# A change to a kernel

A Trainium2 kernel in raw Bass. Each change is traced through the code before it is run; then its result is given, and at the end why.

## The inputs

The reference program's inputs, by name, type and shape:

~~~text
L0_attn_x: float32 [8, 512, 128]
L0_attn_w_q: float32 [128, 1024]
L0_attn_w_kv: float32 [128, 2048]
L0_attn_w_out: float32 [1024, 128]
L0_attn_b_out: float32 [128]
L0_attn_sort_w: float32 [1, 12, 128, 64]
L0_ffn_attn_nw: float32 [128]
L0_ffn_attn_nb: float32 [128]
L0_ffn_wg: float32 [128, 8]
L0_ffn_inter_w: float32 [8, 128, 512]
L0_ffn_inter_b: float32 [8, 512]
L0_ffn_output_w: float32 [8, 512, 128]
L0_ffn_output_b: float32 [8, 128]
L0_ffn_res_inter_w: float32 [128, 512]
L0_ffn_res_inter_b: float32 [512]
L0_ffn_res_output_w: float32 [512, 128]
L0_ffn_res_output_b: float32 [128]
L0_ffn_res_coef: float32 [128, 2]
~~~

## The kernel

This version passes the check below. Parts that the changes do not touch are left out, as marked.

~~~python
from contextlib import ExitStack
import concourse.bass as bass
from concourse import mybir
F32 = mybir.dt.float32
BF16 = mybir.dt.bfloat16
I32 = mybir.dt.int32
ALU = mybir.AluOpType
ACT = mybir.ActivationFunctionType
AX_X = mybir.AxisListType.X
P = 128
TILES = 32
D = 128
DH = 64
HEADS = 16
LOCAL_HEADS = 4
SORT_HEADS = HEADS - LOCAL_HEADS
BUCKETS = 64
W = 8
SEQ = BUCKETS * W
TURNS = 4
TOK = 2 * SEQ
# ... lines 22 to 30 stand in the diff
OUT_OF_SEQUENCE = -1.0e30
def view(t, part, nparts, offset, dims):
    row = t.shape[1]
    return bass.AP(tensor=t, offset=part * row + offset, ap=[[row, nparts]] + dims)
def layer_norm_steps(nc, link, x, stats, small, n, eps, var_ready, wait_root):
    for t in range(n):
        last = nc.vector.bn_stats(stats[:, 6 * t:6 * t + 6], x(t))
    link(last)
    st = stats[:, 0:6 * n].rearrange("p (t s) -> p s t", s=6)
    mean, rstd, a, b, v = (small[:, i * TILES:i * TILES + n] for i in range(5))
    nc.vector.tensor_tensor(a, st[:, 1, :], st[:, 4, :], ALU.add)
    nc.vector.tensor_tensor(b, st[:, 1, :], st[:, 4, :], ALU.subtract)
    link(nc.vector.tensor_tensor(v, st[:, 2, :], st[:, 5, :], ALU.add))
    nc.vector.tensor_scalar(mean, a, 0.5, None, ALU.mult)
    nc.vector.tensor_scalar(v, v, 1.0 / D, eps, ALU.mult, ALU.add)
    link(nc.vector.tensor_tensor(b, b, b, ALU.mult))
    nc.vector.scalar_tensor_tensor(v, b, 0.25, v, ALU.mult, ALU.add).then_inc(var_ready, 1)
    wait_root()
    link(nc.vector.reciprocal(rstd, a))
    link(nc.vector.tensor_tensor(b, rstd, rstd, ALU.mult))
    link(nc.vector.tensor_tensor(b, b, v, ALU.mult))
    link(nc.vector.tensor_scalar(b, b, -0.5, 1.5, ALU.mult, ALU.add))
    link(nc.vector.tensor_tensor(rstd, rstd, b, ALU.mult))
def evacuations():
# ... lines 55 to 65 left out
    for i in range(UNITS + 4):
        if i % 4 == 0 and i < UNITS:
# ... lines 68 to 76 left out
def attention_block(nc, ctx, x_sb, A):
    def sb(name, cols, dt=F32):
        return ctx.enter_context(nc.sbuf_tensor(name, [P, cols], dt))
    def psum(name, cols):
        return ctx.enter_context(nc.psum_tensor(name, [P, cols], F32))
    def sem(name):
        return ctx.enter_context(nc.semaphore(name))
    JOBS, COUNT = evacuations()
    NJOBS = len(JOBS)
    AFTER_PROLOGUE = 1
    w_qkv = sb("w_qkv", 3 * 1024)
    w_out = sb("w_out", 8 * D)
    sort_w = sb("sort_w", SORT_HEADS * BUCKETS)
    bias_out = sb("bias_out", D)
# ... lines 91 to 97 stand in the diff
    k_nat = sb("k_nat", W * 256)
    v_re = sb("v_re", W * 256)
    feats_t = v_re
# ... lines 101 to 117 stand in the diff
    p_wide = sb("p_wide", GROUPS * P)
    stat = sb("stat", 64)
    rstat = sb("rstat", 3 * 16)
    bn = sb("bn", 6 * TILES)
    ln_small = sb("ln_small", 5 * TILES)
    xn_nat = vals[0]
# ... lines 124 to 130 stand in the diff
    consts_ready = sem("consts_ready")
    zeros_ready = sem("zeros_ready")
    pool_chain = sem("pool_chain")
    var_ready = sem("var_ready")
    root_ready = sem("root_ready")
    xn_ready = sem("xn_ready")
    xt_full = sem("xt_full")
    xt_done = sem("xt_done")
    xsum_ready = sem("xsum_ready")
    x_biased = sem("x_biased")
    cur_ready = sem("cur_ready")
    dve_chain = sem("dve_chain")
    r_link = sem("r_link")
    work_full = sem("work_full")
    work_act = sem("work_act")
    work_dve = sem("work_dve")
    r_exped = sem("r_exped")
    r_ready = sem("r_ready")
    own_loaded = sem("own_loaded")
    mixed_loaded = sem("mixed_loaded")
# ... lines 151 to 163 stand in the diff
    e_full = sem("e_full")
    e_done = sem("e_done")
    o_full = sem("o_full")
    o_done = sem("o_done")
    x_flat = x_sb
    xg = x_sb[:, :].rearrange("p (t d) -> p t d", d=D)
    def full(eng, it, name):
        eng.wait_ge(work_full, it * NJOBS + (JOBS[name][0] + 1))
    def emptied(eng, it, name):
        _, who, k = JOBS[name]
        s = work_act if who == "act" else work_dve
        eng.wait_ge(s, it * COUNT[who] + (AFTER_PROLOGUE + k + 1))
    def bank(name, cols=512):
        b = JOBS[name][0] % 2
        return b * 512
# ... lines 179 to 182 left out
    def _(sp):
# ... lines 184 to 188 left out
        sp.dma_start(sort_w[:, :].rearrange("p (h v) -> p h v", h=SORT_HEADS),
# ... lines 190 to 194 left out
        with sp.Fori(0, TURNS) as it:
            for c in range(CHUNKS):
                emptied(sp, it, ("v", c, 3))
                if c == 0:
                    for b in range(2):
                        for g in range(GROUPS):
                            lo = 1 if g == 0 else 0
                            hi = 9 if g == GROUPS - 1 else 10
                            src = BUCKETS * b + GROUPS * g - 1
                            sp.dma_start(view(vals_loc, lo * W, (hi - lo) * W, (b * GROUPS + g) * 256, [[1, 256]]),
                                         view(v_nat, src + lo, hi - lo, 0, [[256, W], [1, 256]])).then_inc(loc_loaded, 16)
                    continue
                dst = vals[(c - 1) % 2]
                for g in range(16):
                    sp.dma_start(view(dst, 0, 64, g * 256, [[1, 256]]),
                                 view(v_nat, 8 * g, 8, 0, [[256, W], [1, 256]])).then_inc(own_loaded, 16)
                emptied(sp, it, ("vr", c, 3))
                for g in range(16):
                    sp.dma_start(view(dst, 64, 64, g * 256, [[1, 256]]),
                                 view(v_re, 8 * g, 8, 0, [[256, W], [1, 256]])).then_inc(mixed_loaded, 16)
    @block.gpsimd
    def _(pool):
        done = [0]
        def link(ins):
            done[0] += 1
            ins.then_inc(pool_chain, 1)
            pool.wait_ge(pool_chain, done[0])
        nc.gpsimd.memset(ident[:, :], 0.0)
        nc.gpsimd.memset(mask_sort[:, :], 1.0)
# ... lines 224 to 241 stand in the diff
                                         base=55, pattern=[[0, W]], channel_multiplier=-1))
        nc.gpsimd.memset(vals_loc[:, :], 0.0).then_inc(zeros_ready, 1)
        pool.wait_ge(zeros_ready, 1)
        nc.gpsimd.memset(stat[:, :], 0.0).then_inc(consts_ready, 1)
        pool.wait_ge(xt_done, 2)
        nc.gpsimd.tensor_copy(xn_cur[:, :], xn_t[:, 0:TOK]).then_inc(cur_ready, 1)
        pool.wait_ge(xn_ready, 8)
        pool.wait_ge(w_loaded, 80)
# ... lines 250 to 258 stand in the diff
            act.wait_ge(var_ready, i + 1)
            nc.scalar.activation(ln_small[:, 2 * TILES:2 * TILES + 16], ln_small[:, 4 * TILES:4 * TILES + 16],
                                 ACT.Sqrt).then_inc(root_ready, 1)
        for n in range(prologue_jobs):
            act.wait_ge(xt_full, n + 1)
            nc.scalar.copy(xn_t[:, n * 512:n * 512 + 512],
                           work[:, (n % 2) * 512:(n % 2) * 512 + 512]).then_inc(xt_done, 1)
        act.sem_inc(work_act, AFTER_PROLOGUE)
        with act.Fori(0, TURNS) as it:
            def empty(name, dst, src):
                full(act, it, name)
                nc.scalar.copy(dst, src).then_inc(work_act, 1)
            def chunk(c):
                for n in range(4):
                    w = bank(("v", c, n))
                    empty(("v", c, n), v_nat[:, n * 512:n * 512 + 512], work[:, w:w + 512])
                for n in range(4):
                    pp, b = divmod(n, 2)
                    w = bank(("k", c, n))
                    if c == 0:
                        o = (pp * 2 + b) * PAD + W
                        empty(("k", c, n), keys_loc[:, o:o + SEQ], work[:, w:w + 512])
                    else:
                        empty(("k", c, n), k_t[:, n * 512:n * 512 + 512], work[:, w:w + 512])
                if c:
                    w = bank(("rt", c))
# ... lines 285 to 291 stand in the diff
                        empty(("kn", c, n), k_nat[:, n * 512:n * 512 + 512], work[:, w:w + 512])
                    act.wait_ge(keys_copied, it * 3 + c)
                    for n in range(4):
                        w = bank(("vr", c, n))
                        empty(("vr", c, n), view(v_re, 0, P, n * 64, [[256, W], [1, 64]]),
                              work[:, w:w + 512].rearrange("p (t d) -> p t d", t=W))
                    for n in range(4):
                        pp, half = divmod(n, 2)
                        w = bank(("kr", c, n))
                        empty(("kr", c, n), view(keys_t, 0, P, pp * 16 * P + 64 + half * 4, [[1, 4], [P, 16], [8, 8]]),
                              work[:, w:w + 512].rearrange("p (t g u) -> p t g u", t=4, g=16))
            for g in range(3):
# ... lines 304 to 328 stand in the diff
                    if u % 4 == 0 and c:
                        full(act, it, ("out", c - 1, 1))
                    act.wait_ge(o_full, it * UNITS + (u + 1))
                    nc.scalar.copy(att_t[:, pp * TOK + b * SEQ:pp * TOK + (b + 1) * SEQ], ps_o[:, :]).then_inc(o_done, 1)
    @block.vector
    def _(dve):
        done = [0]
        def link(ins):
            done[0] += 1
            ins.then_inc(dve_chain, 1)
            dve.wait_ge(dve_chain, done[0])
        for i in range(2):
            dve.wait_ge(x_loaded[i], 16)
            layer_norm_steps(nc, link, lambda t: xg[:, 16 * i + t, :], bn, ln_small, 16, 1e-5,
                             var_ready, lambda: dve.wait_ge(root_ready, i + 1))
            for t in range(16):
                T = 16 * i + t
                ins = nc.vector.tensor_scalar(xn_nat[:, T * D:T * D + D], xg[:, T, :], ln_small[:, t:t + 1],
                                              ln_small[:, TILES + t:TILES + t + 1], ALU.subtract, ALU.mult)
                if t % 4 == 3:
# ... lines 349 to 358 stand in the diff
            rmax, rsum, rinv = (rstat[:, 16 * k:16 * k + SORT_HEADS] for k in range(3))
            lw = [work[:, bank(("logits", g)):bank(("logits", g)) + (8, 4)[g] * 64].rearrange(
                "p (h v) -> p h v", v=BUCKETS) for g in range(2)]
            hs = [(0, 8), (8, 12)]
            R_LINKS = 4
# ... lines 364 to 372 stand in the diff
            rlink(0, nc.vector.tensor_reduce(rmax[:, 8:12], lw[1], AX_X, ALU.max))
            rlink(1, nc.vector.tensor_scalar(rmax, rmax, 0.0, None, ALU.max))
            for g, (a, b) in enumerate(hs):
                nc.vector.scalar_tensor_tensor(
# ... lines 377 to 403 stand in the diff
                        full(dve, it, ("out", c, n))
# ... lines 405 to 443 stand in the diff
        for n in range(prologue_jobs):
            pe.wait_ge(xn_ready, n + 1)
            if n >= 2:
                pe.wait_ge(xt_done, n - 1)
            for t in range(4):
                T = 4 * n + t
                last = nc.tensor.transpose(work[:, (n % 2) * 512 + t * P:(n % 2) * 512 + t * P + P],
                                           xn_nat[:, T * D:T * D + D], ident[:, :])
            last.then_inc(xt_full, 1)
        pe.wait_ge(xt_done, prologue_jobs)
        pe.wait_ge(w_loaded, 80)
        with pe.Fori(0, TURNS) as it:
            def free_bank(name):
# ... lines 457 to 459 left out
                else:
                    pe.wait_ge(work_dve, it * COUNT["dve"] + AFTER_PROLOGUE)
            def chunk(c):
                if c == 0:
                    pe.wait_ge(cur_ready, it + 1)
                for n in range(4):
                    free_bank(("v", c, n))
                    w = bank(("v", c, n))
                    for h in range(2):
                        last = nc.tensor.matmul(work[:, w + h * 256:w + h * 256 + 256],
                                                view(xn_cur, 0, P, 2 * n + h, [[W, P]]),
                                                w_qkv[:, 2048 + c * 256:2048 + c * 256 + 256], start=True, stop=True)
                    last.then_inc(work_full, 1)
                def project(name, part):
                    for n in range(4):
                        free_bank((name, c, n))
                        w = bank((name, c, n))
                        pp, b = divmod(n, 2)
                        o = part * 1024 + (2 * c + pp) * P
                        nc.tensor.matmul(work[:, w:w + 512], w_qkv[:, o:o + P], xn_cur[:, b * SEQ:(b + 1) * SEQ],
                                         start=True, stop=True).then_inc(work_full, 1)
                project("k", 1)
                if c:
                    if c == 1:
                        pe.wait_ge(r_ready, it * 2 + 2)
                    free_bank(("rt", c))
                    w = bank(("rt", c))
                    for h in range(4):
                        hh = 4 * (c - 1) + h
                        last = nc.tensor.transpose(work[:, w + h * P:w + h * P + P], r_blk[:, hh * P:hh * P + P], ident[:, :])
                    last.then_inc(work_full, 1)
# ... lines 491 to 494 left out
                for n in range(4):
                    free_bank(("kn", c, n))
                    w = bank(("kn", c, n))
                    for t in range(2):
                        for pp in range(2):
                            last = nc.tensor.transpose(work[:, w + t * 256 + pp * P:w + t * 256 + pp * P + P],
                                                       view(k_t, 0, P, pp * TOK + 2 * n + t, [[W, P]]),
                                                       ident[:, :])
                    last.then_inc(work_full, 1)
                emptied(pe, it, ("rt", c))
                for h in range(4):
                    free_bank(("vr", c, h))
                    w = bank(("vr", c, h))
                    nc.tensor.matmul(work[:, w:w + 512], r_t[:, h * P:h * P + P],
                                     view(v_nat, 0, P, h * 64, [[256, W], [1, 64]]),
                                     start=True, stop=True).then_inc(work_full, 1)
                emptied(pe, it, ("kn", c, 3))
                for n in range(4):
                    pp, half = divmod(n, 2)
                    free_bank(("kr", c, n))
                    w = bank(("kr", c, n))
                    for t in range(4):
                        for j in range(2):
                            h = 2 * pp + j
                            o = (4 * half + t) * 256 + h * 64
                            last = nc.tensor.matmul(work[64 * j:64 * j + 64, w + t * P:w + t * P + P],
                                                    k_nat[:, o:o + 64], r_t[:, h * P:h * P + P], start=True, stop=True)
                    last.then_inc(work_full, 1)
            pe.wait_ge(xsum_ready, it + 1)
            for g in range(3):
                free_bank(("feats", g))
                w = bank(("feats", g))
                for h in range(4):
                    for part in range(2):
                        o = part * 1024 + (LOCAL_HEADS + 4 * g + h) * 64
                        last = nc.tensor.matmul(work[64 * part:64 * part + 64, w + h * P:w + h * P + P],
                                                w_qkv[:, o:o + 64], xsum_cur[:, :], start=True, stop=True)
                last.then_inc(work_full, 1)
            for g in range(2):
                free_bank(("logits", g))
                emptied(pe, it, ("feats", 1 + g))
                w = bank(("logits", g))
                for h in range((8, 4)[g]):
                    hh = 8 * g + h
                    last = nc.tensor.matmul(work[:, w + h * 64:w + h * 64 + 64], feats_t[:, hh * P:hh * P + P],
                                            sort_w[:, hh * 64:hh * 64 + 64], start=True, stop=True)
                last.then_inc(work_full, 1)
            for i in range(UNITS + 4):
                if i % 4 == 0 and i < UNITS:
                    chunk(i // 4)
                if i < UNITS:
                    c, pp, b = i // 4, i // 2 % 2, i % 2
                    if i % 4 == 0:
                        emptied(pe, it, ("kr", c, 3) if c else ("q", c, 3))
                        if c:
                            pe.wait_ge(keys_copied, it * 3 + c)
# ... lines 551 to 565 stand in the diff
                    pe.wait_ge(o_done, it * UNITS + (4 * c + 4))
                    for n in range(2):
                        free_bank(("out", c, n))
                        w = bank(("out", c, n))
                        for t in range(4):
                            for pp in range(2):
                                o = pp * TOK + (4 * n + t) * P
                                last = nc.tensor.matmul(work[:, w + t * P:w + t * P + P], att_t[:, o:o + P],
# ... lines 574 to 596 stand in the diff
                if 3 <= i <= UNITS + 2:
                    u = i - 3
                    c, pp, b = u // 4, u // 2 % 2, u % 2
                    if u == 0:
                        pe.wait_ge(loc_loaded, it * 256 + 256)
                    elif u % 4 == 0:
                        pe.wait_ge(own_loaded, it * 768 + 256 * c)
                        pe.wait_ge(mixed_loaded, it * 768 + 256 * c)
                    pe.wait_ge(e_done, it * UNITS + (u + 1))
                    if u:
                        pe.wait_ge(o_done, it * UNITS + u)
                    n = WIN if c == 0 else P
                    v = vals_loc if c == 0 else vals[(c - 1) % 2]
# ... lines 610 to 616 stand in the diff
def feed_forward_block(nc, ctx, x_sb, A, out):
    def sb(name, cols, dt=F32):
        return ctx.enter_context(nc.sbuf_tensor(name, [P, cols], dt))
    def psum(name, cols):
        return ctx.enter_context(nc.psum_tensor(name, [P, cols], F32))
    def sem(name):
        return ctx.enter_context(nc.semaphore(name))
    E = EXPERTS
    CH = INTER // P
    ROW = D + 4
    SLOTS = E * CAP
    TOKENS = TILES * P
    GRP = TOKENS // 512
    VEC = E * CH + CH + 2
# ... lines 631 to 642 left out
    cols = sb("cols", VEC)
    ident = sb("ident_b", P)
    before = sb("before", P, BF16)
# ... lines 646 to 656 left out
    s = {n: sb(n, TILES) for n in ("gmax", "cmax", "gsum", "csum", "top", "first", "slot", "kept", "lost", "share")}
# ... lines 658 to 666 left out
    ps_t = psum("ps_t", 1024)
    ps_h = psum("ps_h", 1024)
    ps_o = psum("ps_o_b", 1024)
    ps_g = psum("ps_g", 512)
    ps_l = psum("ps_l", 512)
# ... lines 672 to 716 left out
    def spread(name, n, off=0):
        return view(s[name], 0, P, off, [[1, TILES], [0, n]])
    block = ctx.enter_context(nc.Block())
    @block.sync
    def _(sp):
# ... lines 722 to 735 left out
        sp.dma_start(moe[0:TOKENS, :].rearrange("(t p) d -> p t d", p=P),
                     view(blank, 0, P, 0, [[ROW, TILES], [1, D]])).then_inc(moe_blank, 16)
        def load_weights(e, i):
            sp.dma_start(w1[i][:, :], A["inter_w"][bass.ds(e, 1), :, :].rearrange("a p n -> (a p) n")).then_inc(we_loaded[i], 16)
            sp.dma_start(w2[i][:, :].rearrange("p (c d) -> p c d", d=D),
                         A["output_w"][bass.ds(e, 1), :, :].rearrange("a (c p) d -> p (a c) d", p=P)).then_inc(we_loaded[i], 16)
        def load_rows(e, i):
            sp.dma_start(xe[i][:, :], disp[bass.ds(e * CAP, CAP), :].rearrange("(p j) r -> p (j r)", p=P)).then_inc(xe_loaded[i], 16)
# ... lines 744 to 748 left out
        with sp.Fori(0, E // 2 - 1) as turn:
# ... lines 750 to 767 left out
    def _(pool):
        done = [0]
        def link(ins):
            done[0] += 1
            ins.then_inc(pool_chain, 1)
            pool.wait_ge(pool_chain, done[0])
# ... lines 774 to 777 left out
        link(nc.gpsimd.memset(ident[:, :], 0.0))
        nc.gpsimd.iota(view(blank, 0, P, D, [[ROW * 4, E], [ROW, 4]]).bitcast(I32),
                       pattern=[[CAP, E], [1, 4]], base=TOKENS, channel_multiplier=4).then_inc(blank_ready, 1)
        nc.gpsimd.iota(view(rows, 0, P, D, [[ROW, TILES]]).bitcast(I32), pattern=[[P, TILES]], base=0,
                       channel_multiplier=1).then_inc(blank_ready, 1)
        nc.gpsimd.affine_select(out=ident[:, :], in_=ident[:, :], compare_op=ALU.not_equal, fill=1.0, base=0,
                                pattern=[[-1, P]], channel_multiplier=1)
        nc.gpsimd.affine_select(out=before[:, :], in_=before[:, :], compare_op=ALU.is_gt, fill=0.0, base=0,
                                pattern=[[1, P]], channel_multiplier=-1)
        nc.gpsimd.iota(slot_i[:, :], pattern=[[P, TILES]], base=SLOTS, channel_multiplier=1)
        nc.gpsimd.iota(counts_i[:, 0:E], pattern=[[-1, E]], base=E, channel_multiplier=0)
        link(nc.gpsimd.iota(counts_i[:, E:2 * E], pattern=[[CAP, E]], base=0, channel_multiplier=0))
# ... lines 790 to 792 left out
        for i in range(4):
            t = TILES // 4
            pool.wait_ge(y_ready, 1)
            nc.gpsimd.tensor_tensor(xg[:, t * i:t * i + t, :], xg[:, t * i:t * i + t, :], yg[:, t * i:t * i + t, :],
                                    ALU.add).then_inc(base_ready, 1)
# ... lines 798 to 800 left out
        for t in range(TILES):
            nc.gpsimd.indirect_dma_start(out=disp[:, :], out_offset=bass.IndirectOffsetOnAxis(ap=slot_i[:, t:t + 1], axis=0),
                                         in_=rows[:, t * ROW:t * ROW + ROW], in_offset=None).then_inc(scattered, 16)
        pool.wait_ge(moe_blank, 16)
        for e in range(E):
            i = e % 2
            pool.wait_ge(o_done, BANKS + GRP + 1 + e)
            for j in range(4):
                nc.gpsimd.indirect_dma_start(
                    out=moe[:, :],
                    out_offset=bass.IndirectOffsetOnAxis(ap=view(xe[i], 0, P, j * ROW + D, [[1, 1]]).bitcast(I32), axis=0),
                    in_=eo[i][:, j * D:j * D + D], in_offset=None).then_inc(sent[i], 16)
    def gelu_steps(act, base, i, bias):
        for c in range(CH):
            act.wait_ge(h_full, base + (c + 1))
# ... lines 816 to 818 left out
    def _(act):
# ... lines 820 to 825 left out
        nc.scalar.copy(cols[:, :], ps_l[:, 0:VEC]).then_inc(vecs_done, 1)
        act.wait_ge(vecs_done, 1)
        for n in range(GRP):
            act.wait_ge(t_full, n + 1)
            nc.scalar.activation(a_t[:, n * 512:n * 512 + 512], ps_t[:, (n % 2) * 512:(n % 2) * 512 + 512], ACT.Identity,
                                 scale=cols[:, c_nw:c_nw + 1], bias=cols[:, c_nb:c_nb + 1]).then_inc(t_done, 1)
        act.wait_ge(shift_ready, 1)
        nc.scalar.activation(gates[:, :], gates[:, :], ACT.Exp).then_inc(exp_ready, 1)
# ... lines 834 to 836 left out
        with act.Fori(0, E // 2) as turn:
            for i in range(2):
                act.wait_ge(xt_full, turn * 2 + (i + 1))
                nc.scalar.activation(xe_t[i][:, :], ps_t[:, i * 512:i * 512 + 512], ACT.Identity,
                                     scale=cols[:, c_nw:c_nw + 1], bias=cols[:, c_nb:c_nb + 1]).then_inc(xt_done, 1)
# ... lines 842 to 844 left out
    def _(dve):
        done = [0]
        def link(ins):
            done[0] += 1
            ins.then_inc(dve_chain, 1)
            dve.wait_ge(dve_chain, done[0])
# ... lines 851 to 853 left out
        for t in range(TILES):
            ins = nc.vector.tensor_scalar(yg[:, t, :], xg[:, t, :], ln_small[:, t:t + 1],
                                          ln_small[:, TILES + t:TILES + t + 1], ALU.subtract, ALU.mult)
        ins.then_inc(y_ready, 1)
# ... lines 858 to 861 left out
        for t in range(TILES):
            nc.vector.tensor_scalar(rg[:, t, 0:D], yg[:, t, :], ln_small[:, t:t + 1],
                                    ln_small[:, TILES + t:TILES + t + 1], ALU.subtract, ALU.mult).then_inc(rows_ready, 1)
# ... lines 865 to 870 left out
        nc.vector.tensor_tensor(gt[:, :, E:E + 2], lg[:, :, E:E + 2], spread("cmax", 2), ALU.subtract).then_inc(shift_ready, 1)
# ... lines 872 to 884 left out
        link(nc.vector.tensor_reduce(s["first"][:, :], w1v, AX_X, ALU.max))
        link(nc.vector.tensor_tensor(chv, w1v, spread("first", E), ALU.is_equal))
# ... lines 887 to 897 left out
        nc.vector.tensor_tensor(slot_i[:, :], s["slot"][:, :], s["lost"][:, :], ALU.add).then_inc(slots_ready, 1)
# ... lines 899 to 903 left out
        with dve.Fori(0, GRP // 2) as turn:
            for i in range(2):
                rv = res[i][:, :].rearrange("p (t d) -> p t d", d=D)
                dve.wait_ge(o_full, turn * 2 + (i + 1))
                nc.vector.tensor_tensor(rv, ps_o[:, i * 512:i * 512 + 512].rearrange("p (t d) -> p t d", d=D),
                                        view(res_b2, 0, P, 0, [[0, 4], [1, D]]), ALU.add).then_inc(o_done, 1)
                dve.wait_ge(o_done, turn * 2 + (BANKS + i + 1))
                c0 = s["csum"][:, bass.ds(turn * 8 + 4 * i, 4)].unsqueeze(2).to_broadcast([P, 4, D])
                nc.vector.tensor_tensor(rv, rv, c0, ALU.mult).then_inc(res_link, 1)
                dve.wait_ge(res_link, turn * 2 + (i + 1))
                xs = x_sb[:, bass.ds(turn * 1024 + 512 * i, 512)]
                nc.vector.tensor_tensor(xs, xs, res[i][:, :], ALU.add).then_inc(res_added, 1)
        with dve.Fori(0, E // 2) as turn:
            for i in range(2):
                dve.wait_ge(o_full, turn * 2 + (GRP + 1 + i))
                be = b2[:, bass.ds(turn * (2 * D) + i * D, D)].unsqueeze(1).to_broadcast([P, 4, D])
                nc.vector.tensor_tensor(eo[i][:, :].rearrange("p (t d) -> p t d", d=D),
                                        ps_o[:, i * 512:i * 512 + 512].rearrange("p (t d) -> p t d", d=D),
                                        be, ALU.add).then_inc(o_done, 1)
        dve.wait_ge(res_added, GRP)
        for i in range(4):
            dve.wait_ge(moe_in[i], 16)
            for t in range(TILES // 4 * i, TILES // 4 * (i + 1)):
                ins = nc.vector.scalar_tensor_tensor(xg[:, t, :], yg[:, t, :], s["share"][:, t:t + 1], xg[:, t, :],
                                                     ALU.mult, ALU.add)
            ins.then_inc(fin, 1)
    @block.tensor
    def _(pe):
        pe.wait_ge(consts_ready, 1)
        pe.wait_ge(weights_in, 64)
        nc.tensor.transpose(ps_l[:, 0:VEC], vecs[0:VEC, :], ident[0:VEC, 0:VEC]).then_inc(vecs_full, 1)
        pe.wait_ge(gate_in, 96)
        for n in range(GRP):
# ... lines 937 to 939 left out
            for t in range(4):
                T = 4 * n + t
                last = nc.tensor.transpose(ps_t[:, (n % 2) * 512 + t * P:(n % 2) * 512 + t * P + P], rg[:, T, 0:D],
                                           ident[:, :])
            last.then_inc(t_full, 1)
        for n in range(GRP):
            pe.wait_ge(t_done, n + 1)
            for T in range(4 * n, 4 * n + 4):
                last = nc.tensor.matmul(ps_g[:, T * (E + 2):(T + 1) * (E + 2)], a_t[:, T * P:T * P + P], w_gate[:, :],
                                        start=True, stop=True)
        last.then_inc(g_full, 1)
        pe.wait_ge(chosen_ready, 1)
        nc.tensor.matmul(ps_l[:, 64:64 + TILES * E], before[:, :], chosen_bf[:, :], start=True, stop=False)
        for k in range(1, TILES):
            last = nc.tensor.matmul(ps_l[:, 64 + k * E:64 + TILES * E], ones[:, :], chosen_bf[:, 0:(TILES - k) * E],
                                    start=False, stop=(k == TILES - 1))
        last.then_inc(l_full, 1)
        def inner(base, wa, moving):
            for c in range(CH):
                pe.wait_ge(h_done, base + (c + 1))
                nc.tensor.matmul(ps_h[:, (c % 2) * 512:(c % 2) * 512 + 512], wa[:, c * P:c * P + P], moving,
                                 start=True, stop=True).then_inc(h_full, 1)
        def outer(base, passes, i, wb):
            pe.wait_ge(h_done, base + (BANKS + CH))
            pe.wait_ge(o_done, passes + 1)
            for j in range(4):
                for c in range(CH):
                    last = nc.tensor.matmul(ps_o[:, i * 512 + j * D:i * 512 + j * D + D],
                                            h_t[i][:, c * 512 + j * P:c * 512 + j * P + P],
                                            wb[:, c * D:c * D + D], start=(c == 0), stop=(c == CH - 1))
            last.then_inc(o_full, 1)
        with pe.Fori(0, GRP // 2) as turn:
            for i in range(2):
                base = turn * (2 * CH) + CH * i
                inner(base, res_w1, a_t[:, bass.ds(turn * 1024 + 512 * i, 512)])
                outer(base, turn * 2 + i, i, res_w2)
        with pe.Fori(0, E // 2) as turn:
            for i in range(2):
                base = turn * (2 * CH) + (GRP * CH + CH * i)
                pe.wait_ge(xe_loaded[i], turn * 16 + 16)
                for j in range(4):
                    last = nc.tensor.transpose(ps_t[:, i * 512 + j * P:i * 512 + j * P + P],
                                               xe[i][:, j * ROW:j * ROW + D], ident[:, :])
                last.then_inc(xt_full, 1)
# ... lines 984 to 990 left out
def program(nc, A, out):
    with ExitStack() as outer:
        x_sb = outer.enter_context(nc.sbuf_tensor("x_sb", [P, TILES * D], F32))
# ... lines 994 to 1013 left out
~~~

## The check

Each version is built for the chip and then run in the instruction-level simulator with its race detector on. The run must end, and the outputs must be finite and agree with the reference within bounds. A version can fail by a data race, a semaphore race, a deadlock, NaN or inf, wrong values, a read of memory that it has not written, or a refusal by the build. The simulator fills memory that was never written with NaN and refuses most reads of bytes that still belong to an earlier tile.

## Change 1, to the kernel above

~~~diff
--- before.py
+++ after.py
@@ -22,9 +22,9 @@
 CHUNKS = 4
 UNITS = 16
 GROUPS = 8
-COMBOS = 2 * GROUPS
 WIN = 10 * W
-PAD = SEQ + 2 * W
+WIDE = 12 * W
+PAD = W + SEQ + 3 * W
 EXPERTS = 8
 CAP = 512
 INTER = 512
@@ -91,7 +91,6 @@
     xn_t = sb("xn_t", TILES * P)
     xn_cur = sb("xn_cur", TOK)
     xsum_cur = sb("xsum_cur", P)
-    r_exp = sb("r_exp", SORT_HEADS * BUCKETS)
     r_blk = sb("r_blk", SORT_HEADS * P)
     r_t = sb("r_t", 4 * P)
     v_nat = sb("v_nat", W * 256)
@@ -101,17 +100,16 @@
     k_t = v_re
     keys_t = sb("keys_t", 2 * 16 * P)
     keys_loc = sb("keys_loc", 4 * PAD)
-    q_t = sb("q_t", 2 * TOK)
+    q_diag = sb("q_diag", 4 * TOK)
     vals = [sb(f"vals{i}", 16 * 256) for i in range(2)]
     vals_loc = sb("vals_loc", 16 * 256)
     att_t = sb("att_t", 2 * TOK)
-    s_masked = [sb(f"s_masked{i}", COMBOS * 64) for i in range(2)]
-    p_t = [sb(f"p_t{i}", COMBOS * 64) for i in range(2)]
+    s_masked = sb("s_masked", GROUPS * P)
+    r_exp = s_masked[:, 0:SORT_HEADS * BUCKETS]
+    p_t = [sb(f"p_t{i}", GROUPS * P) for i in range(2)]
     ident = sb("ident", P)
     mask_sort = sb("mask_sort", 64)
-    mask_loc = sb("mask_loc", 64)
-    pick_sort = sb("pick_sort", 16)
-    pick_loc = sb("pick_loc", 24)
+    mask_loc = sb("mask_loc", WIDE)
     edge = sb("edge", GROUPS * 24)
     shifted = [sb(f"shifted{i}", GROUPS * 24) for i in range(2)]
     probs = [sb(f"probs{i}", GROUPS * 24) for i in range(2)]
@@ -124,7 +122,6 @@
     work = psum("work", 1024)
     ps_s = psum("ps_s", 1024)
     ps_e = psum("ps_e", 1024)
-    ps_c = psum("ps_c", 512)
     ps_o = psum("ps_o", 512)
     x_loaded = [sem(f"x_loaded{i}") for i in range(2)]
     w_loaded = sem("w_loaded")
@@ -151,13 +148,14 @@
     loc_loaded = sem("loc_loaded")
     s_full = sem("s_full")
     s_done = sem("s_done")
-    c_full = sem("c_full")
-    c_done = sem("c_done")
+    picked = sem("picked")
+    shifted_ready = sem("shifted_ready")
     exped = sem("exped")
     keys_copied = sem("keys_copied")
     p_spread = sem("p_spread")
     edge_done = sem("edge_done")
     max_done = sem("max_done")
+    p_t_ready = sem("p_t_ready")
     sum_done = sem("sum_done")
     inv_done = sem("inv_done")
     p_ready = sem("p_ready")
@@ -224,18 +222,23 @@
         nc.gpsimd.memset(mask_loc[:, :], 1.0)
         nc.gpsimd.memset(r_blk[:, :], 0.0)
         nc.gpsimd.memset(keys_loc[:, :], 0.0)
+        nc.gpsimd.memset(q_diag[:, :], 0.0)
         link(nc.gpsimd.memset(edge[:, :], 0.0))
         link(nc.gpsimd.affine_select(out=ident[:, :], in_=ident[:, :], compare_op=ALU.not_equal, fill=1.0,
                                      base=0, pattern=[[-1, P]], channel_multiplier=1))
-        for m, p0, n, reach in ((mask_sort, 0, 64, 7), (mask_sort, 64, 64, 7), (mask_loc, 0, WIN, 23)):
-            v = m[p0:p0 + n, :].rearrange("p (a q) -> p a q", q=W)
+        for p0 in (0, 64):
+            v = mask_sort[p0:p0 + 64, :].rearrange("p (u t) -> p u t", t=W)
             link(nc.gpsimd.affine_select(out=v, in_=v, compare_op=ALU.is_ge, fill=0.0, base=0,
                                          pattern=[[-8, 8], [0, 8]], channel_multiplier=1))
-            link(nc.gpsimd.affine_select(out=v, in_=v, compare_op=ALU.is_ge, fill=0.0, base=reach,
+            link(nc.gpsimd.affine_select(out=v, in_=v, compare_op=ALU.is_ge, fill=0.0, base=7,
                                          pattern=[[8, 8], [0, 8]], channel_multiplier=-1))
-        for h in range(2):
-            first = edge[0:64, h * 4 * 24:h * 4 * 24 + W]
-            last = edge[64:128, (h * 4 + 3) * 24:(h * 4 + 3) * 24 + W]
+            v = mask_loc[p0:p0 + 64, :].rearrange("p (w t) -> p w t", t=W)
+            link(nc.gpsimd.affine_select(out=v, in_=v, compare_op=ALU.is_ge, fill=0.0, base=7,
+                                         pattern=[[8, 12], [0, 8]], channel_multiplier=-1))
+            link(nc.gpsimd.affine_select(out=v, in_=v, compare_op=ALU.is_ge, fill=0.0, base=16,
+                                         pattern=[[-8, 12], [0, 8]], channel_multiplier=1))
+            first = edge[p0:p0 + 64, 0:W]
+            last = edge[p0:p0 + 64, 7 * 24:7 * 24 + W]
             link(nc.gpsimd.affine_select(out=first, in_=first, compare_op=ALU.is_ge, fill=OUT_OF_SEQUENCE,
                                          base=-8, pattern=[[0, W]], channel_multiplier=1))
             link(nc.gpsimd.affine_select(out=last, in_=last, compare_op=ALU.is_ge, fill=OUT_OF_SEQUENCE,
@@ -250,9 +253,23 @@
         for i in range(4):
             xv = xg[:, 8 * i:8 * i + 8, :]
             nc.gpsimd.tensor_tensor(xv, xv, view(bias_out, 0, P, 0, [[0, 8], [1, D]]), ALU.add).then_inc(x_biased, 1)
-        with pool.Fori(0, TURNS - 1) as it:
-            full(pool, it, ("q", 3, 3))
-            nc.gpsimd.tensor_copy(xn_cur[:, :], xn_t[:, bass.ds(it * TOK + TOK, TOK)]).then_inc(cur_ready, 1)
+        with pool.Fori(0, TURNS) as it:
+            for u in range(UNITS):
+                if u == 13:
+                    full(pool, it, ("q", 3, 3))
+                    nxt = (it + 1) % TURNS
+                    nc.gpsimd.tensor_copy(xn_cur[:, :], xn_t[:, bass.ds(nxt * TOK, TOK)]).then_inc(cur_ready, 1)
+                pool.wait_ge(p_ready, it * UNITS + (u + 1))
+                if u:
+                    pool.wait_ge(e_full, it * UNITS + u)
+                if u < 4:
+                    shape, src, m = (GROUPS, 4, 24), [[24, GROUPS], [0, 4], [1, 24]], (mask_loc, [[0, GROUPS], [24, 4], [1, 24]])
+                else:
+                    shape, src, m = (2 * GROUPS, W, W), [[W, 2 * GROUPS], [0, W], [1, W]], (mask_sort, [[0, 2 * GROUPS], [W, W], [1, W]])
+                n = shape[0] * shape[1] * shape[2]
+                nc.gpsimd.tensor_tensor(p_wide[:, 0:n].rearrange("p (a m b) -> p a m b", m=shape[1], b=shape[2]),
+                                        view(probs[u % 2], 0, P, 0, src), view(m[0], 0, P, 0, m[1]),
+                                        ALU.mult).then_inc(p_spread, 1)
     @block.scalar
     def _(act):
         for i in range(2):
@@ -285,7 +302,11 @@
                     empty(("rt", c), r_t[:, :], work[:, w:w + 512])
                 for n in range(4):
                     w = bank(("q", c, n))
-                    empty(("q", c, n), q_t[:, n * 512:n * 512 + 512], work[:, w:w + 512])
+                    full(act, it, ("q", c, n))
+                    for j in range(2):
+                        ins = nc.scalar.copy(view(q_diag, 64 * j, 64, n * 1024 + j * 64, [[P, GROUPS], [1, 64]]),
+                                             work[64 * j:64 * j + 64, w:w + 512].rearrange("p (g q) -> p g q", q=64))
+                    ins.then_inc(work_act, 1)
                 if c:
                     for n in range(4):
                         w = bank(("kn", c, n))
@@ -304,25 +325,21 @@
                 w = bank(("feats", g))
                 empty(("feats", g), feats_t[:, g * 512:g * 512 + 512], work[:, w:w + 512])
             emptied(act, it, ("logits", 1))
-            nc.scalar.activation(r_exp[:, :], r_exp[:, :], ACT.Exp).then_inc(r_exped, 1)
+            nc.scalar.activation(r_exp, r_exp, ACT.Exp).then_inc(r_exped, 1)
             for i in range(UNITS + 3):
                 if i % 4 == 0 and i < UNITS:
                     chunk(i // 4)
-                if 1 <= i <= UNITS:
-                    u = i - 1
+                if i < UNITS:
+                    u = i
                     n = GROUPS * (24 if u < 4 else 16)
-                    act.wait_ge(c_done, it * UNITS + (u + 1))
+                    act.wait_ge(shifted_ready, it * UNITS + (u + 1))
                     nc.scalar.activation(shifted[u % 2][:, 0:n], shifted[u % 2][:, 0:n], ACT.Exp,
                                          scale=1.0 if u < 4 else DH ** -0.5).then_inc(exped, 1)
-                    act.wait_ge(p_ready, it * UNITS + (u + 1))
-                    if u:
-                        act.wait_ge(e_full, it * UNITS + u)
-                    if u < 4:
-                        dims, cols = [[24, GROUPS], [0, 4], [1, 24]], GROUPS * 96
-                    else:
-                        dims, cols = [[W, 2 * GROUPS], [0, W], [1, W]], GROUPS * P
-                    nc.scalar.copy(p_wide[:, 0:cols].rearrange("p (a m b) -> p a m b", m=dims[1][1], b=dims[2][1]),
-                                   view(probs[u % 2], 0, P, 0, dims)).then_inc(p_spread, 1)
+                if i >= 2 and i - 2 < UNITS:
+                    v = i - 2
+                    n = WIDE if v < 4 else P
+                    act.wait_ge(e_full, it * UNITS + (v + 1))
+                    nc.scalar.copy(p_t[v % 2][0:n, :], ps_e[0:n, :]).then_inc(e_done, 1)
                 if i >= 3:
                     u = i - 3
                     c, pp, b = u // 4, u // 2 % 2, u % 2
@@ -349,10 +366,9 @@
                     ins.then_inc(xn_ready, 1)
             dve.wait_ge(xn_ready, 4 * (i + 1))
         dve.wait_ge(consts_ready, 1)
-        nc.vector.tensor_reduce(pick_sort[:, :].rearrange("p (k t) -> p k t", k=2),
-                                ident[:, :].rearrange("p (k u t) -> p k t u", k=2, u=8), AX_X, ALU.add)
-        nc.vector.tensor_reduce(pick_loc[:, :].rearrange("p (r t) -> p r t", r=3),
-                                ident[:, 0:96].rearrange("p (m r t) -> p r t m", m=4, r=3), AX_X, ALU.add)
+        dve.wait_ge(cur_ready, 1)
+        nc.vector.tensor_reduce(xsum_cur[:, :], xn_cur[:, :].rearrange("p (b w) -> p b w", w=W), AX_X,
+                                ALU.add).then_inc(xsum_ready, 1)
         dve.wait_ge(x_biased, 4)
         dve.sem_inc(work_dve, AFTER_PROLOGUE)
         with dve.Fori(0, TURNS) as it:
@@ -364,9 +380,6 @@
             def rlink(k, ins):
                 ins.then_inc(r_link, 1)
                 dve.wait_ge(r_link, it * R_LINKS + (k + 1))
-            dve.wait_ge(cur_ready, it + 1)
-            nc.vector.tensor_reduce(xsum_cur[:, :], xn_cur[:, :].rearrange("p (b w) -> p b w", w=W), AX_X,
-                                    ALU.add).then_inc(xsum_ready, 1)
             full(dve, it, ("logits", 0))
             nc.vector.tensor_reduce(rmax[:, 0:8], lw[0], AX_X, ALU.max)
             full(dve, it, ("logits", 1))
@@ -377,27 +390,65 @@
                     r_exp[:, a * 64:b * 64].rearrange("p (h v) -> p h v", v=BUCKETS), lw[g], 0.0,
                     view(rstat, 0, P, a, [[1, b - a], [0, BUCKETS]]), ALU.max, ALU.subtract).then_inc(work_dve, 1)
             dve.wait_ge(r_exped, it + 1)
-            re3 = r_exp[:, :].rearrange("p (h v) -> p h v", v=BUCKETS)
+            re3 = r_exp.rearrange("p (h v) -> p h v", v=BUCKETS)
             rlink(2, nc.vector.tensor_reduce(rsum, re3, AX_X, ALU.add))
             rlink(3, nc.vector.reciprocal(rinv, rsum))
             for b in range(2):
                 nc.vector.tensor_tensor(
                     view(r_blk, 64 * b, 64, 64 * b, [[P, SORT_HEADS], [1, 64]]),
-                    view(r_exp, 64 * b, 64, 0, [[64, SORT_HEADS], [1, 64]]),
+                    view(s_masked, 64 * b, 64, 0, [[64, SORT_HEADS], [1, 64]]),
                     view(rstat, 64 * b, 64, 32, [[1, SORT_HEADS], [0, 64]]), ALU.mult).then_inc(r_ready, 1)
-            def masked(dst, src, u):
-                n, m = (WIN, mask_loc) if u < 4 else (P, mask_sort)
-                return nc.vector.tensor_tensor(view(dst, 0, n, 0, [[64, COMBOS], [1, 64]]),
-                                               src[0:n, :].rearrange("p (c q) -> p c q", q=64),
-                                               view(m, 0, n, 0, [[0, COMBOS], [1, 64]]), ALU.mult)
             for i in range(UNITS + 4):
                 if i % 4 == 0 and 0 < i < UNITS:
                     emptied(dve, it, ("k", i // 4, 3))
                     nc.vector.tensor_copy(view(keys_t, 0, P, 0, [[P, 32], [1, 64]]),
                                           k_t[:, :].rearrange("p (g k) -> p g k", k=64)).then_inc(keys_copied, 1)
                 if i < UNITS:
+                    width, blocks, m = (WIDE, GROUPS, mask_loc) if i < 4 else (64, 2 * GROUPS, mask_sort)
+                    if i == 0:
+                        dve.wait_ge(r_ready, it * 2 + 2)
                     dve.wait_ge(s_full, it * UNITS + (i + 1))
-                    masked(s_masked[i % 2], ps_s, i).then_inc(s_done, 1)
+                    nc.vector.tensor_tensor(s_masked[:, 0:blocks * width].rearrange("p (a k) -> p a k", k=width),
+                                            view(ps_s, 0, P, 0, [[1024 // blocks, blocks], [1, width]]),
+                                            view(m, 0, P, 0, [[0, blocks], [1, width]]), ALU.mult).then_inc(s_done, 1)
+                if 1 <= i <= UNITS:
+                    u = i - 1
+                    k = 24 if u < 4 else 16
+                    sv = shifted[u % 2][:, 0:GROUPS * k].rearrange("p (g k) -> p g k", k=k)
+                    o = 16 + 8 * (u % 2)
+                    ssum, sinv = stat[:, o:o + 8], stat[:, o + 16:o + 24]
+                    dve.wait_ge(exped, it * UNITS + (u + 1))
+                    nc.vector.tensor_reduce(ssum, sv, AX_X, ALU.add).then_inc(sum_done, 1)
+                    dve.wait_ge(sum_done, it * UNITS + (u + 1))
+                    nc.vector.reciprocal(sinv, ssum).then_inc(inv_done, 1)
+                    dve.wait_ge(inv_done, it * UNITS + (u + 1))
+                    if u >= 2:
+                        dve.wait_ge(p_spread, it * UNITS + (u - 1))
+                    pv = probs[u % 2][:, 0:GROUPS * k].rearrange("p (g k) -> p g k", k=k)
+                    nc.vector.tensor_tensor(pv, sv, view(stat, 0, P, o + 16, [[1, GROUPS], [0, k]]),
+                                            ALU.mult).then_inc(p_ready, 1)
+                if i < UNITS:
+                    k = 24 if i < 4 else 16
+                    sv = shifted[i % 2][:, 0:GROUPS * k]
+                    sv3 = sv.rearrange("p (g k) -> p g k", k=k)
+                    smax = stat[:, 8 * (i % 2):8 * (i % 2) + 8]
+                    src = s_masked[:, 0:GROUPS * WIDE].rearrange("p (g m k) -> p g k m", g=GROUPS, m=4) if i < 4 else \
+                        s_masked[:, :].rearrange("p (a u t) -> p a t u", u=W, t=W)
+                    dst = sv3 if i < 4 else sv.rearrange("p (a t) -> p a t", t=W)
+                    dve.wait_ge(s_done, it * UNITS + (i + 1))
+                    nc.vector.tensor_reduce(dst, src, AX_X, ALU.add).then_inc(picked, 1)
+                    dve.wait_ge(picked, it * UNITS + (i + 1))
+                    if i < 4:
+                        nc.vector.tensor_tensor(sv, sv, edge[:, :], ALU.add).then_inc(edge_done, 1)
+                        dve.wait_ge(edge_done, it * 4 + (i + 1))
+                    nc.vector.tensor_reduce(smax, sv3, AX_X, ALU.max).then_inc(max_done, 1)
+                    dve.wait_ge(max_done, it * UNITS + (i + 1))
+                    nc.vector.tensor_tensor(sv3, sv3, view(stat, 0, P, 8 * (i % 2), [[1, GROUPS], [0, k]]),
+                                            ALU.subtract).then_inc(shifted_ready, 1)
+                if i == 14:
+                    dve.wait_ge(cur_ready, it + 2)
+                    nc.vector.tensor_reduce(xsum_cur[:, :], xn_cur[:, :].rearrange("p (b w) -> p b w", w=W), AX_X,
+                                            ALU.add).then_inc(xsum_ready, 1)
                 if i >= 7 and (i - 7) % 4 == 0:
                     c = (i - 7) // 4
                     for n in range(2):
@@ -405,39 +456,6 @@
                         w = bank(("out", c, n))
                         xs = x_flat[:, bass.ds(it * TOK + n * 512, 512)]
                         nc.vector.tensor_tensor(xs, xs, work[:, w:w + 512], ALU.add).then_inc(work_dve, 1)
-                u = i - 1
-                k = 24 if u < 4 else 16
-                if 0 <= u < UNITS:
-                    col = 256 * (u % 2)
-                    cv = ps_c[:, col:col + GROUPS * k].rearrange("p (g k) -> p g k", k=k)
-                    sv = shifted[u % 2][:, 0:GROUPS * k].rearrange("p (g k) -> p g k", k=k)
-                    smax = stat[:, 8 * (u % 2):8 * (u % 2) + 8]
-                    dve.wait_ge(c_full, it * UNITS + (u + 1))
-                    src = cv
-                    if u < 4:
-                        nc.vector.tensor_tensor(sv, cv, edge[:, :].rearrange("p (g k) -> p g k", k=k),
-                                                ALU.add).then_inc(edge_done, 1)
-                        dve.wait_ge(edge_done, it * 4 + (u + 1))
-                        src = sv
-                    nc.vector.tensor_reduce(smax, src, AX_X, ALU.max).then_inc(max_done, 1)
-                    dve.wait_ge(max_done, it * UNITS + (u + 1))
-                    nc.vector.tensor_tensor(sv, src, view(stat, 0, P, 8 * (u % 2), [[1, GROUPS], [0, k]]),
-                                            ALU.subtract).then_inc(c_done, 1)
-                if i >= 2 and i - 2 < UNITS:
-                    v = i - 2
-                    dve.wait_ge(e_full, it * UNITS + (v + 1))
-                    masked(p_t[v % 2], ps_e, v).then_inc(e_done, 1)
-                if 0 <= u < UNITS:
-                    o = 16 + 8 * (u % 2)
-                    ssum, sinv = stat[:, o:o + 8], stat[:, o + 16:o + 24]
-                    dve.wait_ge(exped, it * UNITS + (u + 1))
-                    nc.vector.tensor_reduce(ssum, sv, AX_X, ALU.add).then_inc(sum_done, 1)
-                    dve.wait_ge(sum_done, it * UNITS + (u + 1))
-                    nc.vector.reciprocal(sinv, ssum).then_inc(inv_done, 1)
-                    dve.wait_ge(inv_done, it * UNITS + (u + 1))
-                    pv = probs[u % 2][:, 0:GROUPS * k].rearrange("p (g k) -> p g k", k=k)
-                    nc.vector.tensor_tensor(pv, sv, view(stat, 0, P, o + 16, [[1, GROUPS], [0, k]]),
-                                            ALU.mult).then_inc(p_ready, 1)
     @block.tensor
     def _(pe):
         pe.wait_ge(consts_ready, 1)
@@ -551,15 +569,13 @@
                     if i:
                         pe.wait_ge(s_done, it * UNITS + i)
                     for g in range(GROUPS):
-                        for j in range(2):
-                            if c == 0:
-                                keys = view(keys_loc, 64 * j, 64, (pp * 2 + b) * PAD + g * 64, [[1, WIN]])
-                            else:
-                                keys = view(keys_t, 64 * j, 64, (pp * 16 + b * 8 + g) * P, [[1, P]])
-                            n = WIN if c == 0 else P
-                            o = pp * TOK + b * SEQ + g * 64
-                            last = nc.tensor.matmul(ps_s[0:n, j * 512 + g * 64:j * 512 + g * 64 + 64], keys,
-                                                    q_t[64 * j:64 * j + 64, o:o + 64], start=True, stop=True)
+                        if c == 0:
+                            keys = view(keys_loc, 0, P, (pp * 2 + b) * PAD + g * 64, [[1, WIDE]])
+                        else:
+                            keys = view(keys_t, 0, P, (pp * 16 + b * 8 + g) * P, [[1, P]])
+                        o = (pp * 16 + b * 8 + g) * P
+                        last = nc.tensor.matmul(ps_s[:, g * P:g * P + (P if c else WIDE)], q_diag[:, o:o + P], keys,
+                                                start=True, stop=True)
                     last.then_inc(s_full, 1)
                 if i >= 7 and (i - 7) % 4 == 0:
                     c = (i - 7) // 4
@@ -574,23 +590,12 @@
                                                         w_out[:, (2 * c + pp) * D:(2 * c + pp) * D + D],
                                                         start=(pp == 0), stop=(pp == 1))
                         last.then_inc(work_full, 1)
-                if 1 <= i <= UNITS:
-                    u = i - 1
-                    k, n, pick = (24, WIN, pick_loc) if u < 4 else (16, P, pick_sort)
-                    pe.wait_ge(s_done, it * UNITS + (u + 1))
-                    if u:
-                        pe.wait_ge(c_done, it * UNITS + u)
-                    for g in range(GROUPS):
-                        col = 256 * (u % 2) + g * k
-                        last = nc.tensor.matmul(ps_c[:, col:col + k], s_masked[u % 2][0:n, g * P:g * P + P],
-                                                pick[0:n, :], start=True, stop=True)
-                    last.then_inc(c_full, 1)
                 if 2 <= i <= UNITS + 1:
                     u = i - 2
                     pe.wait_ge(p_spread, it * UNITS + (u + 1))
                     if u:
                         pe.wait_ge(e_done, it * UNITS + u)
-                    n = 96 if u < 4 else P
+                    n = WIDE if u < 4 else P
                     for g in range(GROUPS):
                         last = nc.tensor.transpose(ps_e[0:n, g * P:g * P + P], p_wide[:, g * n:g * n + n], ident[:, :])
                     last.then_inc(e_full, 1)
@@ -610,7 +615,7 @@
                     for g in range(GROUPS):
                         for j in range(2):
                             o = (b * GROUPS + g) * 256 + (2 * pp + j) * 64
-                            q = j * 512 + g * 64
+                            q = g * P + j * 64
                             last = nc.tensor.matmul(ps_o[64 * j:64 * j + 64, g * 64:g * 64 + 64], v[0:n, o:o + 64],
                                                     p_t[u % 2][0:n, q:q + 64], start=True, stop=True)
                     last.then_inc(o_full, 1)
~~~

### Trace

1. The diff in order.
 - Constants: COMBOS goes, WIDE = 96, PAD goes from 528 to 544.
 - Buffers: `r_exp` becomes a slice of a single `s_masked`. `q_t` becomes `q_diag` (4096 columns), `mask_loc` gets 96 columns, and the `pick_*` buffers and `ps_c` go.
 - Semaphores: `c_full`/`c_done` go; `picked`, `shifted_ready` and an unused `p_t_ready` come.
 - Pool: `q_diag` memset, new masks and edges, and a loop that writes `p_wide` and copies `xn_cur`.
 - ACT: block-diagonal q evacuation; exp on `shifted_ready`; `ps_e` to `p_t`.
 - DVE: xsum moves to the prologue and i == 14; mask, reduce over keys, softmax.
 - PE: scores with queries on partitions, no pick matmuls, new `p_t` index.

2. Space, in bytes per partition. The weights and `bias_out` make 19968. `xn_t`, `xn_cur`, `xsum_cur`, `r_blk`, `r_t` add 29184 (49152). `v_nat`, `k_nat`, `v_re` bring 73728. `keys_t` 16384, `keys_loc` 8704 and `q_diag` 16384 bring 115200. `vals`, `vals_loc`, `att_t` bring 172544. `s_masked` 4096 and `p_t` 8192 bring 184832. `ident`, masks, `edge`, `shifted`, `probs` bring 189824; `p_wide` 193920; `stat`, `rstat`, `bn`, `ln_small` 195776; `x_sb` 212160. The Trainium skill's SBUF page gives 224 KiB less 16 KiB, that is 212992. It fits by under 1 KiB. Lines 994-1013 are left out, so an allocation there cannot be judged. PSUM: 2+2+2+1 = 7 banks.

3. Scores. Does `q_diag` match its reader? ACT writes partitions 64j.., offset `n * 1024 + j * 64`, step 128 over 8 groups, with n = 2pp+b. PE reads `(pp * 16 + b * 8 + g) * P` = n*1024 + g*128. Off-diagonal zeros come from the Pool memset, which precedes `consts_ready`; PE waits for that, and ACT follows PE through `xt_full`. Contracting 128 partitions therefore gives head j on output partitions 64j. Local keys: g = 7 reads 448..543, inside PAD 544, and the tail is zeroed by the memset. Overwrite: ACT's q copy of chunk c+1 waits for a matmul that PE issues after the scores of i = 4c+3, and the TensorE page says matmuls complete in order. The two copies with one increment are FIFO on ACT. This matches.

4. Masks. Local column w*8+t with query p = 8u+t': `7+8w-p >= 0` gives w >= u, and `16-8w+p >= 0` gives w <= u+2. The (g m k) view with k = 24 sums over m, and three consecutive w have distinct residues mod 3, so each slot gets one term. Edge: group 0, u = 0, w = 0 is residue 0; group 7, u = 7, w = 9 is residue 0 as well. Both lie in the first W columns, on both 64-partition halves. Sorted: `(a u t)` sums over u under a block-diagonal mask, which is symmetric, so exchanging keys and queries keeps it valid. The DVE view of `ps_s` is `[[128, 8],[1, 96]]` or `[[64, 16],[1, 64]]`; local columns 96..127 of each group are never read. Values hold.

5. Can the `r_exp` alias collide with `s_masked`? At i = 0 DVE waits `r_ready` at it*2+2, so both `r_blk` multiplies have read it, and ACT's exp ended before `r_exped`. At the next turn the write of `r_exp` follows i = 15, whose reduce was waited for with `picked` it*16+16. Each mask write at i follows the `picked` wait of i-1. Closed.

6. The softmax chain at u = 0, 1, 15. DVE writes `shifted[i % 2]`, waits `picked`, `edge_done` (it*4+i+1, local only) and `max_done`, and increments `shifted_ready`. ACT exps, and DVE waits `exped`. The `shifted` reuse two trips later follows DVE's own read in trip i-1. `probs[u % 2]` waits `p_spread` it*16+u-1, meaning u-2 is spread. For u = 0, 1 of a later turn there is no such wait; does something else order it? DVE had waited full ("out",3,1) at i = 19, which PE issues after `o_done` 16, hence after `e_done`, `e_full` and all 16 spreads. Ordered.

7. `p_wide` on Pool: all operands are SBUF, legal for GpSimd. For u > 0 it waits `e_full` it*16+u, so the transposes of u-1 are finished. For u = 0 the `p_ready` wait carries step 6's order. The local expansion writes 768 columns, and PE transposes slices of 96 into `ps_e[0:96, ...]`. ACT copies the same 96 rows, and the o matmul reads 80 of them. Columns `g*P + j*64` match partition j*64+q before the transpose. Dropped key buckets 10 and 11 are masked to zero.

8. `p_t[v % 2]` is rewritten by ACT at i = v+2. Its former reader, o matmul v-2, was waited for through `o_full` in ACT's trip i-1. `ps_e`: PE waits `e_done` it*16+u. `ps_s`: PE waits `s_done` it*16+i. No two engines meet in a bank. Each of these semaphores has one incrementing engine, 16 per turn.

9. `xn_cur` and xsum. Pool at u = 13 waits full ("q",3,3), the last projection that reads `xn_cur`. DVE's earlier xsum read precedes `xsum_ready` it+1, which PE waited for before that job. DVE at i = 14 waits `cur_ready` it+2: 1 from the prologue plus it+1 copies. Rewriting `xsum_cur` there is after the feats matmuls, because DVE saw logits 1 full. The last turn copies tile 0 again: `cur_ready` 5, `xsum_ready` 5, harmless. `(it + 1) % TURNS` is an expression form the printed code did not use; whether the builder lowers it is not shown.

10. Deadlock. Trip 3: ACT exp 3 needs DVE 3, which needs scores 3. ACT v = 1 needs PE transposes u = 1 in trip 3, which need Pool u = 1 and DVE trip 2. o u = 0 needs ACT v = 0 in trip 2. Trip 7: PE "out" needs `o_done` 4 from ACT trip 6, which needs PE trip 6 and DVE trip 6 only; DVE empties "out" at its trip 7 and so frees PE's chunk at 8. Trip 14: DVE's `cur_ready` wait needs Pool past u = 12, that is `p_ready` 13 from DVE trip 13 and `e_full` 12 from PE trip 13, plus PE chunk 3 at trip 12. No cycle.

11. Weighing. No fault was found. The riskiest new access is `s_masked` sharing bytes with `r_exp`, closed by `dve.wait_ge(r_ready, it * 2 + 2)` and the `picked` wait. What remains open is the margin of under 1 KiB and the modulo expression. The forecast is that the version passes.

Verdict before the run: it passes the check (chance of passing: 85 in 100).

### Result

The version passed the check.

## Why change 1 passed

A near version failed with a data race:

~~~text
RaceCondition: Single-core race (core 0)
WRITE(probs1) without proper synchronization with prior op READ(probs1) which is Pool instruction #47, but this WRITE is only synchronized with Pool instructions through #46.
Prior Instruction I-350 :  PL TensorTensor wait:S[e_full]>=R[Pool_tmp_325] out=[dt.float32@p_wide_set:[[1024, 128], [1, 1024]]] in=[dt.float32@probs1_set:[[192, 128], [8, 16], [0, 8], [1, 8]], dt.float32@mask_sort_set:[[64, 128], [0, 16], [1, 64]]] op=AluOpType.mult  update:S[p_spread]++1
[cut]
~~~

From that version to this one:

~~~diff
--- before.py
+++ after.py
@@ -423,4 +423,6 @@
                     nc.vector.reciprocal(sinv, ssum).then_inc(inv_done, 1)
                     dve.wait_ge(inv_done, it * UNITS + (u + 1))
+                    if u >= 2:
+                        dve.wait_ge(p_spread, it * UNITS + (u - 1))
                     pv = probs[u % 2][:, 0:GROUPS * k].rearrange("p (g k) -> p g k", k=k)
                     nc.vector.tensor_tensor(pv, sv, view(stat, 0, P, o + 16, [[1, GROUPS], [0, k]]),
~~~

It holds. The weakest place is reuse of `probs[u % 2]`: Pool now reads it in the `p_spread` multiply while DVE rewrites it two units later. In the earlier kernel ACT did the spread before its next `exped`, so the `exped` wait covered the read; moving the spread to Pool removed that.

The line that keeps it is `dve.wait_ge(p_spread, it * UNITS + (u - 1))`: u-2 is the (u-1)th spread of the turn.

The near version differs only by that wait, and its message names WRITE(probs1) against a Pool read of `probs1` with `mask_sort`. Up to trip 15 the code orders the pair indirectly: `s_full` for trip i comes after PE's trip i-1, which waited for the spread of i-3, exactly u-2 for u = i-1. Trip 16 has no scores, so u = 15 writes `probs1` with only the spread of 12 proven. The unproven read is u = 13's, likely Pool #47; #46 is then likely the `xn_cur` copy just before it, which DVE saw through `cur_ready` at i == 14.

For u = 0 and 1 of a later turn, `full(dve, it, ("out", c, n))` at i = 19 follows `o_done` 16, hence all 16 spreads. The rule, a reader on another engine must be waited for before a rewrite, is the message's.

On a chip. No chip run of this version is shown, and a pass in the simulator leaves that open.

The trace in hindsight. Step 6 decided it: it recounted "`p_spread` it*16+u-1, meaning u-2 is spread" and found the separate order for u = 0 and 1 through `o_done` 16. It did not see that the wait is indispensable at u = 15 alone, and step 11 named the `s_masked` and `r_exp` alias as riskiest instead. The result settles step 9's open doubt about `(it + 1) % TURNS` and step 2's about space, which rested on left-out lines 994-1013: the build took both. The total recounts to 212160, within about 208 KiB.

To carry over. When a read of a double-buffered tile moves to another engine, check which wait now covers the rewrite, and check the last trips of a software pipeline, where a stage that ordered it indirectly has already stopped.
